# First output slot of the adapter product: weight staging, last channel pair and matmul order reworked across all engines

A Trainium2 kernel in raw Bass, reviewed for correctness before it was run.

## The reference

~~~python
import numpy as np
import jax
import jax.numpy as jnp
def _softmax(x, axis=-1):
    return jax.nn.softmax(x, axis=axis)
def _gelu(x):
    return jax.nn.gelu(x, approximate=True)
def _silu(x):
    return jax.nn.silu(x)
def _sigmoid(x):
    return jax.nn.sigmoid(x)
def _layernorm(x, axis=-1, eps=1e-05):
    m = jnp.mean(x, axis=axis, keepdims=True)
    v = jnp.var(x, axis=axis, keepdims=True)
    return (x - m) / jnp.sqrt(v + eps)
def _scatter_add(tgt, idx, src, axis=0):
    return tgt.at[idx].add(src)
def _segment_sum(src, seg, n):
    return jax.ops.segment_sum(src, seg, n)
kernel_name = 'mk_cond_resid_d2_seqx_r4_3362b5'
def setup_inputs(seed: int=0):
    np.random.seed(seed)
    _w = jnp.asarray
    def _rec_inputs():
        import jax
        import jax.numpy as jnp
        _rk = jax.random.key(seed)
        x = -0.0003929 + 0.9999 * jax.random.normal(jax.random.fold_in(_rk, 1), (32, 64, 1024), jnp.float32)
        _lenS = 64 - jax.random.randint(jax.random.fold_in(_rk, 7), (32,), 0, max(1, 64 // 4) + 1, jnp.int32)
        _lenS2 = 64 - jax.random.randint(jax.random.fold_in(_rk, 8), (32,), 0, max(1, 64 // 4) + 1, jnp.int32)
        itok_B_8_3872 = jax.random.randint(jax.random.fold_in(_rk, 11), (32,), 8, 3873, jnp.int32)
        itok_B_3_7 = jax.random.randint(jax.random.fold_in(_rk, 12), (32,), 3, 8, jnp.int32)
        return (x, itok_B_8_3872, itok_B_3_7)
    x, itok_B_8_3872, itok_B_3_7 = _rec_inputs()
    def _L0_cond_setup():
        import math
        import jax, jax.numpy as jnp
        import numpy as np
        H, N, B, L = (64, 64, 16, 1024)
        DT_MIN, DT_MAX = (0.001, 0.1)
        def _get_kernel(log_dt, C, log_A_real, A_imag, length):
            Cc = C[..., 0] + 1j * C[..., 1]
            dt = jnp.exp(log_dt)
            A = -jnp.exp(log_A_real) + 1j * A_imag
            dtA = A * dt[:, None]
            P = dtA[:, :, None] * jnp.arange(length, dtype=jnp.float32)
            Cs = Cc * (jnp.exp(dtA) - 1.0) / A
            K = 2.0 * jnp.einsum('hn,hnl->hl', Cs, jnp.exp(P)).real
            return K
        key = jax.random.key(seed)
        ks = jax.random.split(key, 6)
        u = jax.random.normal(ks[0], (B, H, L), dtype=jnp.float32)
        length = jax.random.randint(ks[1], (B,), 0, L)
        log_dt = jax.random.uniform(ks[2], (H,), dtype=jnp.float32) * (math.log(DT_MAX) - math.log(DT_MIN)) + math.log(DT_MIN)
        C = jax.random.normal(ks[3], (H, N, 2), dtype=jnp.float32)
        log_A_real = jnp.log(0.5 * jnp.ones((H, N), dtype=jnp.float32))
        A_imag = math.pi * jnp.broadcast_to(jnp.arange(N, dtype=jnp.float32), (H, N))
        D = jax.random.normal(ks[4], (H,), dtype=jnp.float32)
        return {'u': u, 'length': length, 'log_dt': log_dt, 'C': C, 'log_A_real': log_A_real, 'A_imag': A_imag, 'D': D}
    _L0_cond_all = _L0_cond_setup()
    _L0_cond_in = {k: v for k, v in _L0_cond_all.items() if k in ('log_dt', 'C', 'log_A_real', 'A_imag', 'D')}
    del _L0_cond_all
    def _L1_cond_setup():
        import jax, jax.numpy as jnp
        import numpy as np
        MAX_LORAS, OUT, IN = (8, 1024, 1024)
        B, S = (4, 512)
        key = jax.random.key(seed)
        k1, k2, k3 = jax.random.split(key, 3)
        x = jax.random.normal(k1, (B, S, IN), dtype=jnp.float32)
        weight = jax.random.normal(k2, (MAX_LORAS, OUT, IN), dtype=jnp.float32) * 0.02
        adapter_ids = jax.random.randint(k3, (B,), 0, MAX_LORAS, dtype=jnp.int32)
        return {'x': x, 'weight': weight, 'adapter_ids': adapter_ids}
    _L1_cond_all = _L1_cond_setup()
    _L1_cond_in = {k: v for k, v in _L1_cond_all.items() if k in ('weight',)}
    del _L1_cond_all
    return {'x': x, 'itok_B_8_3872': itok_B_8_3872, 'itok_B_3_7': itok_B_3_7, 'L0_cond_log_dt': _L0_cond_in['log_dt'], 'L0_cond_C': _L0_cond_in['C'], 'L0_cond_log_A_real': _L0_cond_in['log_A_real'], 'L0_cond_A_imag': _L0_cond_in['A_imag'], 'L0_cond_D': _L0_cond_in['D'], 'L1_cond_weight': _L1_cond_in['weight']}
def reference(x, itok_B_8_3872, itok_B_3_7, L0_cond_log_dt, L0_cond_C, L0_cond_log_A_real, L0_cond_A_imag, L0_cond_D, L1_cond_weight):
    import jax
    import jax.numpy as jnp
    def _L0_cond_ref(u, length, log_dt, C, log_A_real, A_imag, D):
        import math
        import jax, jax.numpy as jnp
        import numpy as np
        H, N, B, L = (64, 64, 16, 1024)
        DT_MIN, DT_MAX = (0.001, 0.1)
        def _get_kernel(log_dt, C, log_A_real, A_imag, length):
            Cc = C[..., 0] + 1j * C[..., 1]
            dt = jnp.exp(log_dt)
            A = -jnp.exp(log_A_real) + 1j * A_imag
            dtA = A * dt[:, None]
            P = dtA[:, :, None] * jnp.arange(length, dtype=jnp.float32)
            Cs = Cc * (jnp.exp(dtA) - 1.0) / A
            K = 2.0 * jnp.einsum('hn,hnl->hl', Cs, jnp.exp(P)).real
            return K
        Bq, Hq, Lq = u.shape
        mask = (jnp.arange(Lq) < length[:, None]).astype(u.dtype)
        u_m = u * mask[:, None, :]
        kernel = _get_kernel(log_dt, C, log_A_real, A_imag, Lq)
        n = 2 * Lq
        k_f = jnp.fft.rfft(kernel, n=n)
        u_f = jnp.fft.rfft(u_m, n=n)
        y = jnp.fft.irfft(u_f * k_f, n=n)[..., :Lq]
        y = y + u_m * D[:, None]
        return y * mask[:, None, :]
    def _L1_cond_ref(x, weight, adapter_ids):
        import jax, jax.numpy as jnp
        import numpy as np
        MAX_LORAS, OUT, IN = (8, 1024, 1024)
        B, S = (4, 512)
        w = weight[adapter_ids]
        return jnp.einsum('bsi,boi->bso', x, w)
    x = x + _L0_cond_ref(x, itok_B_8_3872, L0_cond_log_dt, L0_cond_C, L0_cond_log_A_real, L0_cond_A_imag, L0_cond_D)
    x = x + _L1_cond_ref(x, L1_cond_weight, itok_B_3_7)
    return x
_drawn_inputs = setup_inputs
def setup_inputs(seed=0):
    import zlib
    import numpy as np
    out = dict(_drawn_inputs(seed))
    spreads = {'L0_cond_log_A_real': (-0.6931471824645996, 0.2)}
    factors = {}
    for name, (base, spread) in spreads.items():
        noise = np.random.default_rng([zlib.crc32(name.encode()), seed]).standard_normal(out[name].shape)
        drawn = base * np.exp(spread * noise) if base else spread * noise
        out[name] = jnp.asarray(drawn.astype(out[name].dtype))
    for name, factor in factors.items():
        out[name] = (out[name] * factor).astype(out[name].dtype)
    return out
~~~

## The kernel before

This version passed the check below.

Parts that the change does not touch are left out, as marked.

~~~python
import math
from contextlib import ExitStack
import concourse.bass as bass
from concourse import mybir
class Chain:
    def __init__(self, engine, semaphore):
        self.engine, self.semaphore, self.base, self.n = engine, semaphore, 0, 0
    def turn(self, base):
        self.base, self.n = base, 0
    def mark(self, instruction):
        self.n += 1
        instruction.then_inc(self.semaphore, 1)
    def link(self, instruction):
        self.mark(instruction)
        self.engine.wait_ge(self.semaphore, self.base + self.n)
def ssm_conv_then_adapter_kernel(nc, x_in, control_in, params_in, w_in, out):
    f32, f32r, f16, i32 = mybir.dt.float32, mybir.dt.float32r, mybir.dt.float16, mybir.dt.int32
    ALU = mybir.AluOpType
    ACT = mybir.ActivationFunctionType
    AX = mybir.AxisListType.X
    P = 128
    B, H, L = out.shape
    N = P // 2
    NA = w_in.shape[0]
    NB = L // P
    COL = NB * B
    GH = 8
    NG = H // GH
    NPAIR = GH // 2
    S = 32
    KROW = L + P
    COPIES = 32
    RUN = P // COPIES
    Q = 4
    CQ = NB // Q
    SLOTS = (B + NA) // 2
    SURE = B // 2
    POS = 2 * (SLOTS + 1)
    FIELDS = 8
    F_B0, F_B1, F_FIRST, F_ADAPTER, F_TWO, F_ACTIVE, F_NUMBER, F_ODD = range(FIELDS)
    EARLY_QUARTERS = (2, 5)
    WARM_START, WARM_MIDDLE = 26, 12
    PEEL = 4
    HALF = L // 2
    SCALED = 3
    INV_2PI = 1.0 / (2.0 * math.pi)
    TWO_PI_HI = 6.28125
    TWO_PI_LO = 2.0 * math.pi - TWO_PI_HI
    PI_BELOW = 3.141592
    TWO_PI = 2.0 * math.pi
    HALF_BELOW = PI_BELOW / TWO_PI
    LOG2E = 1.0 / math.log(2.0)
    LN2_HI = 0.693359375
    LN2_LO = math.log(2.0) - LN2_HI
    ctx = ExitStack()
    with ctx:
        def sem(name):
            return ctx.enter_context(nc.semaphore(name))
        def tile(where, name, shape, dt=f32):
            return where.enter_context(nc.sbuf_tensor(name, shape, dt))
        z = tile(ctx, "z", [P, H, COL])
        z_group = z[:, :, :].rearrange("p (g h) n -> p g (h n)", g=NG)
        z_pair = z[:, :, :].rearrange("p (k e) n -> p k e n", e=2)
        z_hcb = z[:, :, :].rearrange("p h (c b) -> p c h b", c=NB)
        mask = tile(ctx, "mask", [P, NB, B])
        ident = tile(ctx, "ident", [P, P])
        table = tile(ctx, "table", [1, (SLOTS + 1) * FIELDS], i32)
        with ExitStack() as early:
            tile(early, "lower_quarters_of_w_hi", [P, NB // 2, L])
            w_raw_early = tile(early, "w_raw_early", [P, NB // 2, L])
        w_hi = tile(ctx, "w_hi", [P, NB, L], f32r)
        with ExitStack() as early:
            skip_row = tile(early, "skip_row", [P, GH])
            k_scaled = tile(early, "k_scaled", [S, GH, S])
            ones = tile(early, "ones", [P, P])
            scratch = tile(early, "scratch", [P, 10 * H])
            magnitude = tile(early, "magnitude", [P, NPAIR, 2 * COL])
            tile(early, "rest_of_lower_quarters_of_w_lo", [P, NB // 2 * L - GH * S - GH - P - 10 * H - NPAIR * 2 * COL])
            x16 = tile(early, "x16", [P, 2, 2, GH * COL], f16)
        w_lo = tile(ctx, "w_lo", [P, NB, L], f32r)
        with ExitStack() as early:
            mag = tile(early, "mag", [P, 2, H, S])
            phase = tile(early, "phase", [P, 2, GH, S])
            turns = tile(early, "turns", [P, 2, GH, S], i32)
            sine = tile(early, "sine", [P, 2, GH, S])
            factor = tile(early, "factor", [P, 2, GH, S])
            swapped = tile(early, "swapped", [P, GH, S])
            left = tile(early, "left", [P, GH, S])
            k_tile = tile(early, "k_tile", [S, GH, S, 2], f16)
            ctl = tile(early, "ctl", [P, 1024])
        w_raw = tile(ctx, "w_raw", [P, NB, L])
        def raw(s, q):
            if isinstance(s, int) and s == 0 and q < 2:
                return w_raw_early[:, CQ * (1 - q):CQ * (2 - q), :]
            return w_raw[:, CQ * q:CQ * (q + 1), :]
        with ExitStack() as early:
            strips = tile(early, "strips", [P, NPAIR, 2, L])
            mid = tile(early, "mid", [P, 2, 2, COL])
            small = tile(early, "small", [P, 38 * H])
        strips16 = strips[:, :, :, :].bitcast(f16).rearrange("p k e (d m two) -> p k e two d m", two=2, d=NB)
        z_hi = tile(ctx, "z_hi", [P, 2, NB, P], f32r)
        z_lo = tile(ctx, "z_lo", [P, 2, NB, P], f32r)
        o_tile = tile(ctx, "o_tile", [P, 2, L])
        taken = [0]
        def small_tile(n, dt=f32, parts=P):
            v = small[0:parts, taken[0]:taken[0] + n]
            taken[0] += n
            assert taken[0] <= 38 * H
            return v if dt == f32 else v.bitcast(dt)
        params = small_tile(6 * H)
        exponent = params[:, 0:2 * H]
# ... lines 112 to 148 left out
        at = [0]
        def ctl_tile(n, dt=f32, parts=B):
            v = ctl[0:parts, at[0]:at[0] + n]
            at[0] += n
# ... lines 153 to 174 left out
        banks = [ctx.enter_context(nc.psum_tensor(f"bank{i}", [P, 512], f32)) for i in range(8)]
# ... lines 176 to 180 left out
        k_row = nc.dram_tensor("k_row", [H, KROW], f32, kind="Internal")
        k_rows = k_row[:, P:KROW].rearrange("(g h) (a b) -> g a h b", g=NG, a=S)
        k_dram = nc.dram_tensor("k_padded", [H, COPIES, KROW], f32, kind="Internal")
# ... lines 184 to 189 left out
        consts = sem("consts")
        dve_step, pool_step = sem("dve_step"), sem("pool_step")
        dre_ready = sem("dre_ready")
        e_ready = sem("e_ready")
# ... lines 194 to 196 left out
        coef_ready = sem("coef_ready")
        least_ready, slots_placed = sem("least_ready"), sem("slots_placed")
        table_rows, table_ready = sem("table_rows"), sem("table_ready")
        angle_step = sem("angle_step")
        angle_ready, sine_ready = sem("angle_ready"), sem("sine_ready")
        factor_ready, swap_ready = sem("factor_ready"), sem("swap_ready")
        left_ready = sem("left_ready")
        skip_ready = sem("skip_ready")
# ... lines 205 to 208 left out
        k_made, k_scaled_ready = sem("k_made"), sem("k_scaled_ready")
        k_hi_ready, k_out = sem("k_hi_ready"), sem("k_out")
        k_stored, k_copied = sem("k_stored"), sem("k_copied")
        first_copied = [sem(f"first_copied{k}") for k in range(NPAIR)]
        zeros_ready, zeros_stored = sem("zeros_ready"), sem("zeros_stored")
        strip_in = [[sem(f"strip_in{k}_{e}") for e in range(2)] for k in range(NPAIR)]
        conv_done = sem("conv_done")
        masked = sem("masked")
        added, added_last = sem("added"), sem("added_last")
        early_hi_ready, early_lo_ready = sem("early_hi_ready"), sem("early_lo_ready")
        raw_in = [sem(f"raw_in{q}") for q in range(Q)]
        diag_ready = sem("diag_ready")
        w_hi_ready, w_lo_ready = sem("w_hi_ready"), sem("w_lo_ready")
        w_used = sem("w_used")
        z_hi_ready, z_lo_ready = sem("z_hi_ready"), sem("z_lo_ready")
        out_act, out_dve = sem("out_act"), sem("out_dve")
        stored = [sem("stored0"), sem("stored1")]
        all_stored = sem("all_stored")
        NCONST = 17
        block = ctx.enter_context(nc.Block())
        def field(engine, s, f, top):
            return engine.value_load(table[0:1, bass.ds(s * FIELDS + f, 1)], min_val=0, max_val=top)
        def slot_loop(engine, body):
            for s in range(1, PEEL):
                body(s, s % 2, s // 2)
            with engine.Fori(PEEL // 2, SURE // 2) as t:
                for par in range(2):
                    body(2 * t + par, par, t)
            with engine.Fori(SURE // 2, SLOTS // 2) as t:
                for par in range(2):
                    active = field(engine, 2 * t + par, F_ACTIVE, 1)
                    with engine.If(active == 1):
                        body(2 * t + par, par, t)
        def last_slot(engine, body):
            but_two = engine.value_load(table[0:1, SLOTS * FIELDS + F_NUMBER:SLOTS * FIELDS + F_NUMBER + 1],
                                  min_val=SURE - 2, max_val=SLOTS - 2)
            odd = field(engine, SLOTS, F_ODD, 1)
            with engine.If(odd == 1):
# ... lines 247 to 250 left out
        def _(sp):
# ... lines 252 to 260 left out
            def copy_rows(g):
                sp.wait_ge(k_stored, 16 * (g + 1))
                sp.dma_start(k_dram[g * GH:(g + 1) * GH].rearrange("h q n -> q h n"),
                             k_row[g * GH:(g + 1) * GH].unsqueeze(0).to_broadcast([COPIES, GH, KROW])
                             ).then_inc(k_copied, 16)
            def copy_first_rows(k):
                sp.wait_ge(k_stored, 16)
                sp.dma_start(k_dram[2 * k:2 * k + 2].rearrange("h q n -> q h n"),
                             k_row[2 * k:2 * k + 2].unsqueeze(0).to_broadcast([COPIES, 2, KROW])
                             ).then_inc(first_copied[k], 16)
            def load_strips(g, k):
                if g == 0:
                    sp.wait_ge(first_copied[k], 16)
                else:
                    sp.wait_ge(conv_done, (g - 1) * NPAIR + k + 1)
                for e in range(2):
                    sp.dma_start(strips[:, k, e, :], strip_source(g * GH + 2 * k + e)).then_inc(strip_in[k][e], 16)
            def load_weights(s, adapter, q):
                if not (isinstance(s, int) and s == 0):
                    sp.wait_ge(w_lo_ready, Q * (s - 1) + q + 1)
                sp.dma_start(raw(s, q).rearrange("p c n -> p (c n)"),
                             w_in[bass.ds(adapter, 1), q].rearrange("o p n -> (o p) n")
                             ).then_inc(raw_in[q], 16)
            sp.wait_ge(zeros_stored, 16)
            for k in range(NPAIR):
                copy_first_rows(k)
            for g in range(NG - 1):
                if g > 0:
                    sp.wait_ge(k_copied, 16 * g)
                for k in range(NPAIR):
                    load_strips(g, k)
                    if k == 1:
                        copy_rows(g + 1)
                if g in EARLY_QUARTERS:
                    if g == EARLY_QUARTERS[0]:
                        sp.wait_ge(least_ready, 1)
                        first_adapter = sp.value_load(least_adapter[0:1, 0:1], min_val=0, max_val=NA - 1)
                    load_weights(0, first_adapter, EARLY_QUARTERS.index(g))
            sp.wait_ge(k_copied, 16 * (NG - 1))
            for k in range(NPAIR):
                load_strips(NG - 1, k)
            sp.wait_ge(table_ready, 1)
            for q in (2, 3):
                load_weights(0, first_adapter, q)
            def weights_ahead(s):
                first = field(sp, s, F_FIRST, 1)
                adapter = field(sp, s, F_ADAPTER, NA - 1)
                with sp.If(first == 1):
                    for q in range(Q):
                        load_weights(s, adapter, q)
                with sp.Else():
                    for q in range(Q):
                        sp.wait_ge(raw_in[q], 16 * s)
                        sp.sem_inc(raw_in[q], 16)
            def store_slot(s, par):
# ... lines 316 to 319 left out
                sp.wait_ge(out_dve, s + 1)
                sp.dma_start(out[bass.ds(b0, 1)].rearrange("o h n -> (o h) n"),
                             o_tile[0:H, par, :]).then_inc(stored[par], 16)
                sp.dma_start(out[bass.ds(b1, 1)].rearrange("o h n -> (o h) n"),
                             o_tile[H:P, par, :], cond=two == 1).then_inc(stored[par], 16)
            def slot(s, par, t):
                weights_ahead(s + 1)
                store_slot(s - 1, 1 - par)
# ... lines 328 to 337 left out
        def _(pool):
# ... lines 339 to 371 left out
            PER = 2
            def left_factor(g):
                chain.turn(base + PER * g)
                pool.wait_ge(factor_ready, g + 1)
                if not (isinstance(g, int) and g == 0):
                    pool.wait_ge(k_made, g)
                nc.gpsimd.tensor_copy(skip_row[0:1, :], d_row[0:1, bass.ds(g * GH, GH)]).then_inc(skip_ready, 1)
                chain.link(nc.gpsimd.tensor_tensor(left[:, :, :], factor[:, 0, :, :],
                                                   alpha[:, bass.ds(g * GH, GH)].unsqueeze(2).to_broadcast([P, GH, S]),
                                                   ALU.mult))
                pool.wait_ge(swap_ready, 2 * (g + 1))
                chain.link(nc.gpsimd.tensor_tensor(swapped[:, :, :], swapped[:, :, :],
                                                   beta[:, bass.ds(g * GH, GH)].unsqueeze(2).to_broadcast([P, GH, S]),
                                                   ALU.mult))
                nc.gpsimd.tensor_tensor(left[:, :, :], left[:, :, :], swapped[:, :, :], ALU.add).then_inc(left_ready, 1)
            def add_masked(g, pairs=range(NPAIR)):
                pool.wait_ge(x_loaded, g + 1)
                for k in pairs:
                    n = g * NPAIR + k
                    pool.wait_ge(masked, 2 * (n + 1))
                    nc.gpsimd.tensor_tensor(z_pair[:, bass.ds(n, 1)].rearrange("p o e n -> p (o e n)"),
                                            z_pair[:, bass.ds(n, 1)].rearrange("p o e n -> p (o e n)"),
                                            mid[:, k % 2, :, :].rearrange("p e n -> p (e n)"), ALU.add).then_inc(added, 1)
            left_factor(0)
            left_factor(1)
            left_factor(2)
            add_masked(0, [0, 1])
            with pool.Fori(1, NG - 2) as g:
                left_factor(g + 2)
                add_masked(g - 1, [2, 3])
                add_masked(g, [0, 1])
            add_masked(NG - 3, [2, 3])
            def add_identity(s, quarters=range(Q)):
                for q in quarters:
                    pool.wait_ge(raw_in[q], 16 * (s + 1))
                    for c in range(CQ * q, CQ * (q + 1)):
                        diagonal = raw(s, q)[:, c - CQ * q, c * P:(c + 1) * P]
                        nc.gpsimd.tensor_tensor(diagonal, diagonal,
                                                ident[:, :], ALU.add).then_inc(diag_ready, 1)
            add_masked(NG - 2, [0])
            add_identity(0, [0, 1])
            add_masked(NG - 2, [1, 2, 3])
            add_masked(NG - 1, [0, 1, 2])
            add_identity(0, [2, 3])
            def slot(s):
                first = field(pool, s, F_FIRST, 1)
                with pool.If(first == 1):
                    add_identity(s)
                with pool.Else():
                    pool.wait_ge(diag_ready, NB * s)
                    pool.sem_inc(diag_ready, NB)
            pool.wait_ge(table_ready, 1)
            with pool.Fori(1, SLOTS) as s:
                slot(s)
        @block.scalar
        def _(act):
            def scaled_magnitudes(g):
                for h in range(g * GH, (g + 1) * GH):
                    last = nc.scalar.activation(mag[:, :, h, :], power.rearrange("p (e s) -> p e s", e=2), ACT.Exp,
                                                scale=dre[:, h:h + 1])
                last.then_inc(mag_ready, 1)
            def rest_of_magnitudes():
                act.wait_ge(e_ready, 1)
# ... lines 435 to 441 left out
            def sines(g):
                act.wait_ge(angle_ready, g + 1)
                if not (isinstance(g, int) and g == 0):
                    act.wait_ge(factor_ready, g)
                nc.scalar.activation(sine[:, :, :, :].rearrange("p e h s -> p (e h s)"),
                                     phase[:, :, :, :].rearrange("p e h s -> p (e h s)"),
                                     ACT.Sin, bias=halfpi, scale=TWO_PI).then_inc(sine_ready, 1)
            def exchange(g):
                act.wait_ge(factor_ready, g + 1)
                if not (isinstance(g, int) and g == 0):
                    act.wait_ge(left_ready, g)
# ... lines 453 to 471 left out
            def x_high(g):
# ... lines 473 to 475 left out
                nc.scalar.activation(x16[:, bass.ds(g % 2, 1), 0, :].rearrange("p o n -> p (o n)"),
                                     z_group[:, bass.ds(g, 1), :].rearrange("p o n -> p (o n)"), ACT.Copy,
                                     scale=x_scale[:, bass.ds(g, 1)]).then_inc(x_hi_ready, 1)
            sines(0)
            act.wait_ge(zeros_ready, 1)
# ... lines 481 to 506 left out
            sum_x(3)
            with act.Fori(4, NG) as g:
                sines(g)
                exchange(g)
                x_high(g - 1)
                k_high(g)
                store_k(g)
                sum_x(g)
            x_high(NG - 1)
            def split_high(s, quarters=range(Q)):
                for q in quarters:
                    act.wait_ge(diag_ready, NB * s + CQ * (q + 1))
                    if not (isinstance(s, int) and s == 0):
                        act.wait_ge(w_used, Q * (s - 1) + q + 1)
                    elif q >= 2:
                        act.wait_ge(w_lo_ready, Q - q)
                    cs = slice(CQ * q, CQ * (q + 1))
                    nc.scalar.copy(w_hi[:, cs, :].rearrange("p c n -> p (c n)"),
                                   raw(s, q).rearrange("p c n -> p (c n)")).then_inc(w_hi_ready, 1)
            def high_parts(b, par, channels, done):
                for j in range(2):
                    nc.scalar.copy(z_hi[:, par, :, j * H + channels.start:j * H + channels.stop],
                                   z_hcb[:, :, channels, bass.ds(b[j], 1)].rearrange("p c h o -> p c (h o)")
                                   ).then_inc(done, 1)
            def gather_high(s, par):
                b = [field(act, s, f, B - 1) for f in (F_B0, F_B1)]
                if not (isinstance(s, int) and s < 2):
                    act.wait_ge(w_used, Q * (s - 1))
                high_parts(b, par, slice(0, H), z_hi_ready)
            def finish(s, par, t):
                act.wait_ge(w_used, Q * (s + 1))
                if not (isinstance(t, int) and t == 0):
                    act.wait_ge(stored[par], 32 * t)
                nc.scalar.copy(o_tile[:, par, 0:HALF], slot_ps[par][0][:, :]).then_inc(out_act, 1)
            def slot(s, par, t):
                gather_high(s, par)
                first = field(act, s, F_FIRST, 1)
                with act.If(first == 1):
                    split_high(s)
                with act.Else():
                    act.wait_ge(w_hi_ready, Q * s)
                    act.sem_inc(w_hi_ready, Q)
                finish(s - 1, 1 - par, t - 1 + par)
            def finish_last(m, par):
                act.wait_ge(w_used, Q * (m + 2))
                act.wait_ge(stored[par], 16 * (m + (1 - par)))
                nc.scalar.copy(o_tile[:, par, 0:HALF], slot_ps[par][0][:, :]).then_inc(out_act, 1)
            split_high(0, [0, 1])
            act.wait_ge(table_ready, 1)
            first_slot = [field(act, 0, f, B - 1) for f in (F_B0, F_B1)]
            act.wait_ge(added, (NG - 1) * NPAIR)
            act.wait_ge(conv_done, (NG - 1) * NPAIR + 2)
            high_parts(first_slot, 0, slice(0, H - GH), early_hi_ready)
            act.wait_ge(added, NG * NPAIR - 1)
            act.wait_ge(added_last, 1)
            high_parts(first_slot, 0, slice(H - GH, H), z_hi_ready)
            split_high(0, [2, 3])
            slot_loop(act, slot)
            last_slot(act, finish_last)
        @block.vector
        def _(dve):
            v = nc.vector
            chain = Chain(dve, dve_step)
            link = chain.link
            steps = Chain(dve, angle_step)
            scale_chain = Chain(dve, scale_step)
            def expm1_parts(x, n):
# ... lines 574 to 581 left out
                link(v.tensor_scalar(scale2[:, 0:n], k, 127.0, float(1 << 23), ALU.add, ALU.mult))
            def reduce_angle(r, k, x, limits, last):
                link(v.tensor_scalar(k, x, INV_2PI, None, ALU.mult))
                link(v.scalar_tensor_tensor(x, k, -TWO_PI_HI, x, ALU.mult, ALU.add))
                link(v.scalar_tensor_tensor(r, k, -TWO_PI_LO, x, ALU.mult, ALU.add))
                last(v.tensor_scalar(r, r, *limits, ALU.max, ALU.min))
            v.memset(mid[0:H, 0, 0, 0:P], 0.0).then_inc(zeros_ready, 1)
            dve.wait_ge(params_loaded, 16)
            expm1_parts(exponent, 2 * H)
# ... lines 591 to 610 left out
            def factors(g):
                dve.wait_ge(sine_ready, g + 1)
                dve.wait_ge(mag_ready, min(g, SCALED) + 1 if isinstance(g, int) else SCALED + 1)
                if not (isinstance(g, int) and g == 0):
                    dve.wait_ge(k_made, g)
                v.tensor_tensor(factor[:, :, :, :], sine[:, :, :, :], mag[:, :, bass.ds(g * GH, GH), :],
                                ALU.mult).then_inc(factor_ready, 1)
            def k_scaled_out(g):
                dve.wait_ge(k_made, g + 1)
# ... lines 620 to 643 left out
            def x_low(g):
                dve.wait_ge(x_hi_ready, g + 1)
                buffer = x16[:, bass.ds(g % 2, 1), :, :].rearrange("p o e n -> p (o e) n")
                v.scalar_tensor_tensor(buffer[:, 1, :], z_group[:, bass.ds(g, 1), :].rearrange("p o n -> p (o n)"),
                                       x_scale[:, bass.ds(g, 1)], buffer[:, 0, :],
                                       ALU.mult, ALU.subtract).then_inc(x_lo_ready, 1)
            def mask_pair(g, k):
                n = g * NPAIR + k
                dve.wait_ge(conv_done, n + 1)
# ... lines 653 to 691 left out
            link(v.tensor_tensor(crossed, e_ri, turned, ALU.mult))
            v.tensor_tensor(alpha, product[:, 0:H], product[:, H:2 * H], ALU.subtract).then_inc(coef_ready, 1)
            v.tensor_tensor(beta, crossed[:, 0:H], crossed[:, H:2 * H], ALU.add).then_inc(coef_ready, 1)
            factors(0)
# ... lines 696 to 750 left out
            link(v.tensor_scalar(ids, ids, 0.0, NA - 1.0, ALU.max, ALU.min))
            v.tensor_reduce(least_adapter, ids[0:1, 0:B], AX, ALU.min).then_inc(least_ready, 1)
            with dve.Fori(2, NG - 3) as g:
                turn(g)
# ... lines 755 to 791 left out
            link(v.tensor_copy(out_t[:, F_ACTIVE, :], there[:, 0, :]))
            link(v.tensor_scalar(out_t[:, F_NUMBER, ns - 1:ns], number, -2.0, None, ALU.add))
            link(v.tensor_scalar(out_t[:, F_ODD, ns - 1:ns], number, 0.5, -0.25, ALU.mult, ALU.add))
            link(v.tensor_copy(odd, out_t[:, F_ODD, ns - 1:ns]))
            link(v.scalar_tensor_tensor(out_t[:, F_ODD, ns - 1:ns], odd, -2.0, number, ALU.mult, ALU.add))
            v.memset(table[0:1, 6:7], 0).then_inc(table_ready, 1)
            def split_low(s, q):
                dve.wait_ge(w_hi_ready, Q * s + q + 1)
                cs = slice(CQ * q, CQ * (q + 1))
                v.tensor_tensor(w_lo[:, cs, :], raw(s, q), w_hi[:, cs, :].bitcast(f32),
                                ALU.subtract).then_inc(w_lo_ready, 1)
            def low_parts(b, par, channels, done):
                for j in range(2):
                    v.tensor_tensor(z_lo[:, par, :, j * H + channels.start:j * H + channels.stop],
                                    z_hcb[:, :, channels, bass.ds(b[j], 1)].rearrange("p c h o -> p c (h o)"),
                                    z_hi[:, par, :, j * H + channels.start:j * H + channels.stop].bitcast(f32),
                                    ALU.subtract).then_inc(done, 1)
            def gather_low(s, par):
                b = [field(dve, s, f, B - 1) for f in (F_B0, F_B1)]
                dve.wait_ge(z_hi_ready, 2 * (s + 1))
                low_parts(b, par, slice(0, H), z_lo_ready)
            def finish(s, par, t):
                dve.wait_ge(w_used, Q * (s + 1))
                if not (isinstance(t, int) and t == 0):
                    dve.wait_ge(stored[par], 32 * t)
                v.tensor_copy(o_tile[:, par, HALF:L], slot_ps[par][1][:, :]).then_inc(out_dve, 1)
            def slot(s, par, t):
                gather_low(s, par)
                first = field(dve, s, F_FIRST, 1)
                with dve.If(first == 1):
                    for q in range(Q):
                        split_low(s, q)
                with dve.Else():
                    dve.wait_ge(w_lo_ready, Q * s)
                    dve.sem_inc(w_lo_ready, Q)
                finish(s - 1, 1 - par, t - 1 + par)
            def finish_last(m, par):
                dve.wait_ge(w_used, Q * (m + 2))
                dve.wait_ge(stored[par], 16 * (m + (1 - par)))
                v.tensor_copy(o_tile[:, par, HALF:L], slot_ps[par][1][:, :]).then_inc(out_dve, 1)
            mask_pair(NG - 2, 2)
            split_low(0, 0)
            mask_pair(NG - 2, 3)
            split_low(0, 1)
            mask_pair(NG - 1, 0)
            mask_pair(NG - 1, 1)
            first_slot = [field(dve, 0, f, B - 1) for f in (F_B0, F_B1)]
            dve.wait_ge(early_hi_ready, 2)
            low_parts(first_slot, 0, slice(0, H - GH), early_lo_ready)
            mask_pair(NG - 1, 2)
            mask_pair(NG - 1, NPAIR - 1)
            dve.wait_ge(masked, 2 * NG * NPAIR)
            dve.wait_ge(x_loaded, NG)
            last_pair = z_pair[:, H // 2 - 1, :, :].rearrange("p e n -> p (e n)")
            v.tensor_tensor(last_pair, last_pair, mid[:, (NPAIR - 1) % 2, :, :].rearrange("p e n -> p (e n)"),
                            ALU.add).then_inc(added_last, 1)
            dve.wait_ge(z_hi_ready, 2)
            low_parts(first_slot, 0, slice(H - GH, H), z_lo_ready)
            for q in (2, 3):
                split_low(0, q)
            slot_loop(dve, slot)
            last_slot(dve, finish_last)
        @block.tensor
        def _(pe):
            mm = nc.tensor.matmul
            def k_rows_made(g):
                pe.wait_ge(left_ready, g + 1)
                pe.wait_ge(skip_ready, g + 1)
                if not (isinstance(g, int) and g == 0):
                    pe.wait_ge(k_scaled_ready, g)
                for i in range(GH):
                    mm(k_ps[0:S, i * S:(i + 1) * S], left[:, i, :], factor[:, 1, i, :], start=(i == 0), stop=False)
                last = mm(k_ps[0:S, 0:GH * S].rearrange("a (h b) -> a h b", b=S)[:, :, 0], corner, skip_row[:, :],
                          start=False, stop=True)
                last.then_inc(k_made, 1)
            def convolve(g, k):
                if k == 0:
                    pe.wait_ge(x_lo_ready, g + 1)
                if not (isinstance(g, int) and g == 0):
                    pe.wait_ge(masked, 2 * ((g - 1) * NPAIR + k + 1))
                for e in range(2):
                    pe.wait_ge(strip_in[k][e], 16 * (g + 1))
                    col = (2 * k + e) * COL
                    for d in range(NB):
                        for k_part, x_part in ((0, 0), (0, 1), (1, 0)):
                            last = mm(conv_ps[k][:, e * COL + d * B:(e + 1) * COL], strips16[:, k, e, k_part, d, :],
                                      x16[:, bass.ds(g % 2, 1), x_part, col:col + (NB - d) * B].rearrange("p o n -> p (o n)"),
                                      start=(d == 0 and k_part == x_part), stop=(d == NB - 1 and k_part == 1))
                last.then_inc(conv_done, 1)
            def sum_x_bound(g):
                pe.wait_ge(x_sums_ready, NPAIR * (g + 1))
                if not (isinstance(g, int) and g == 0):
                    pe.wait_ge(x_scale_ready, g)
                mm(x_bound_ps, ones[:, :], x_sums, start=True, stop=True).then_inc(x_bound_summed, 1)
            pe.wait_ge(consts, NCONST + 1)
            sum_x_bound(0)
            pe.wait_ge(bound_ready, 1)
            mm(k_bound_ps, ones[:, :], c_over_a[:, 0:H], start=True, stop=True).then_inc(k_bound_summed, 1)
            k_rows_made(0)
            for _ in range(WARM_START):
                mm(banks[5][:, 0:P], ones[:, :], ones[:, :], start=True, stop=True)
            k_rows_made(1)
            convolve(0, 0)
# ... lines 895 to 899 left out
            sum_x_bound(2)
            with pe.Fori(1, NG - 2) as g:
                convolve(g, 0)
                k_rows_made(g + 2)
# ... lines 904 to 907 left out
            for k in range(3):
                convolve(NG - 2, k)
            pe.wait_ge(slots_placed, 1)
            for f in range(3):
                last = mm(table_ps[0:1, f * POS:(f + 1) * POS], values[:, f:f + 1], match, start=True, stop=True)
            last.then_inc(table_rows, 1)
            convolve(NG - 2, 3)
            for k in range(NPAIR):
                convolve(NG - 1, k)
            def slot(s, par, t):
                pe.wait_ge(z_lo_ready, 2 * (s + 1))
                if not (isinstance(s, int) and s < 2):
                    pe.wait_ge(out_act, s - 1)
                    pe.wait_ge(out_dve, s - 1)
                for q in range(Q):
                    pe.wait_ge(w_lo_ready, Q * s + q + 1)
                    for c in range(CQ * q, CQ * (q + 1)):
                        for left_, right in ((z_hi, w_hi), (z_hi, w_lo), (z_lo, w_hi)):
                            for half in range(2):
                                last = mm(slot_ps[par][half][:, :], left_[:, par, c, :],
                                          right[:, c, half * HALF:(half + 1) * HALF],
                                          start=(c == 0 and left_ is z_hi and right is w_hi),
                                          stop=(c == NB - 1 and left_ is z_lo))
                    last.then_inc(w_used, 1)
            pe.wait_ge(w_hi_ready, 1)
            pe.wait_ge(table_ready, 1)
            for _ in range(WARM_MIDDLE):
                mm(banks[5][:, :], w_hi[:, 0, 0:P], w_hi[:, 0, 0:HALF], start=True, stop=True)
            pe.wait_ge(masked, 2 * NG * NPAIR)
            pe.wait_ge(early_lo_ready, 2)
            slot(0, 0, 0)
            slot_loop(pe, slot)
def kernel(**inputs):
    import numpy as np
    import concourse.bacc as bacc
    from concourse import mybir as mb
    from concourse.bass_utils import run_bass_kernel_spmd
    x = np.asarray(inputs["x"])
    B, H, L = x.shape
    P, GH, Q = 128, 8, 4
    NB = L // P
# ... lines 949 to 952 left out
    NA = w.shape[0]
    arrays = {
        "x": x.reshape(B, H // GH, GH, NB, P).transpose(1, 4, 2, 3, 0).reshape(H // GH, P, GH * NB * B),
        "control": np.concatenate([np.tile(lens, (P, 1)), np.tile(ids, (P, 1)), np.tile(ids, P // B)[:, None]], 1),
        "params": np.concatenate([np.tile(log_dt, (P, 1)), *(np.tile(m.T, (2, 1)) for m in (log_a, a_imag, c[..., 0], c[..., 1])),
                                  np.tile(d, (P, 1))], 1),
        "w": w.reshape(NA, L, Q, NB // Q, P).transpose(0, 2, 4, 3, 1).reshape(NA, Q, P, NB // Q * L),
    }
    arrays = {k: np.ascontiguousarray(v) for k, v in arrays.items()}
    nc = bacc.Bacc("TRN2", target_bir_lowering=False, num_devices=1)
    args = [nc.dram_tensor(f"in_{k}", v.shape, mb.dt.from_np(v.dtype), kind="ExternalInput").ap() for k, v in arrays.items()]
    out = nc.dram_tensor("out", (B, H, L), mb.dt.float32, kind="ExternalOutput").ap()
# ... lines 965 to 967 left out
~~~

## The change

The change drops the separate early staging area and loads all four quarters of the first adapter's weights into `w_raw` once the early tiles underneath are finished. The last channel pair of the first slot takes a short path: DVE adds only the two needed batch columns into `last_pair_first_slot`, then forms their high and low parts itself, while the full in-place add of that pair follows. On the tensor engine a new `first_slot` interleaves products with `w_hi` ahead of products with `w_lo`, so matmuls can start as soon as each high quarter exists. The middle warm-up matmuls are removed.

~~~diff
--- before.py
+++ after.py
@@ -37,10 +37,9 @@
     SURE = B // 2
     POS = 2 * (SLOTS + 1)
     FIELDS = 8
     F_B0, F_B1, F_FIRST, F_ADAPTER, F_TWO, F_ACTIVE, F_NUMBER, F_ODD = range(FIELDS)
-    EARLY_QUARTERS = (2, 5)
-    WARM_START, WARM_MIDDLE = 26, 12
+    WARM_START = 26
     PEEL = 4
     HALF = L // 2
     SCALED = 3
     INV_2PI = 1.0 / (2.0 * math.pi)
@@ -64,11 +63,9 @@
         z_hcb = z[:, :, :].rearrange("p h (c b) -> p c h b", c=NB)
         mask = tile(ctx, "mask", [P, NB, B])
         ident = tile(ctx, "ident", [P, P])
         table = tile(ctx, "table", [1, (SLOTS + 1) * FIELDS], i32)
-        with ExitStack() as early:
-            tile(early, "lower_quarters_of_w_hi", [P, NB // 2, L])
-            w_raw_early = tile(early, "w_raw_early", [P, NB // 2, L])
+        last_pair_first_slot = tile(ctx, "last_pair_first_slot", [P, 2, NB, 2])
         w_hi = tile(ctx, "w_hi", [P, NB, L], f32r)
         with ExitStack() as early:
             skip_row = tile(early, "skip_row", [P, GH])
             k_scaled = tile(early, "k_scaled", [S, GH, S])
@@ -88,11 +85,9 @@
             left = tile(early, "left", [P, GH, S])
             k_tile = tile(early, "k_tile", [S, GH, S, 2], f16)
             ctl = tile(early, "ctl", [P, 1024])
         w_raw = tile(ctx, "w_raw", [P, NB, L])
-        def raw(s, q):
-            if isinstance(s, int) and s == 0 and q < 2:
-                return w_raw_early[:, CQ * (1 - q):CQ * (2 - q), :]
+        def raw(q):
             return w_raw[:, CQ * q:CQ * (q + 1), :]
         with ExitStack() as early:
             strips = tile(early, "strips", [P, NPAIR, 2, L])
             mid = tile(early, "mid", [P, 2, 2, COL])
@@ -214,8 +209,9 @@
         strip_in = [[sem(f"strip_in{k}_{e}") for e in range(2)] for k in range(NPAIR)]
         conv_done = sem("conv_done")
         masked = sem("masked")
         added, added_last = sem("added"), sem("added_last")
+        last_hi_ready, last_lo_ready = sem("last_hi_ready"), sem("last_lo_ready")
         early_hi_ready, early_lo_ready = sem("early_hi_ready"), sem("early_lo_ready")
         raw_in = [sem(f"raw_in{q}") for q in range(Q)]
         diag_ready = sem("diag_ready")
         w_hi_ready, w_lo_ready = sem("w_hi_ready"), sem("w_lo_ready")
@@ -277,9 +273,9 @@
                     sp.dma_start(strips[:, k, e, :], strip_source(g * GH + 2 * k + e)).then_inc(strip_in[k][e], 16)
             def load_weights(s, adapter, q):
                 if not (isinstance(s, int) and s == 0):
                     sp.wait_ge(w_lo_ready, Q * (s - 1) + q + 1)
-                sp.dma_start(raw(s, q).rearrange("p c n -> p (c n)"),
+                sp.dma_start(raw(q).rearrange("p c n -> p (c n)"),
                              w_in[bass.ds(adapter, 1), q].rearrange("o p n -> (o p) n")
                              ).then_inc(raw_in[q], 16)
             sp.wait_ge(zeros_stored, 16)
             for k in range(NPAIR):
@@ -290,18 +286,16 @@
                 for k in range(NPAIR):
                     load_strips(g, k)
                     if k == 1:
                         copy_rows(g + 1)
-                if g in EARLY_QUARTERS:
-                    if g == EARLY_QUARTERS[0]:
-                        sp.wait_ge(least_ready, 1)
-                        first_adapter = sp.value_load(least_adapter[0:1, 0:1], min_val=0, max_val=NA - 1)
-                    load_weights(0, first_adapter, EARLY_QUARTERS.index(g))
             sp.wait_ge(k_copied, 16 * (NG - 1))
             for k in range(NPAIR):
                 load_strips(NG - 1, k)
+            sp.wait_ge(least_ready, 1)
+            first_adapter = sp.value_load(least_adapter[0:1, 0:1], min_val=0, max_val=NA - 1)
+            sp.wait_ge(factor_ready, NG)
             sp.wait_ge(table_ready, 1)
-            for q in (2, 3):
+            for q in range(Q):
                 load_weights(0, first_adapter, q)
             def weights_ahead(s):
                 first = field(sp, s, F_FIRST, 1)
                 adapter = field(sp, s, F_ADAPTER, NA - 1)
@@ -404,16 +398,14 @@
             def add_identity(s, quarters=range(Q)):
                 for q in quarters:
                     pool.wait_ge(raw_in[q], 16 * (s + 1))
                     for c in range(CQ * q, CQ * (q + 1)):
-                        diagonal = raw(s, q)[:, c - CQ * q, c * P:(c + 1) * P]
+                        diagonal = raw(q)[:, c - CQ * q, c * P:(c + 1) * P]
                         nc.gpsimd.tensor_tensor(diagonal, diagonal,
                                                 ident[:, :], ALU.add).then_inc(diag_ready, 1)
-            add_masked(NG - 2, [0])
-            add_identity(0, [0, 1])
-            add_masked(NG - 2, [1, 2, 3])
+            add_masked(NG - 2)
             add_masked(NG - 1, [0, 1, 2])
-            add_identity(0, [2, 3])
+            add_identity(0)
             def slot(s):
                 first = field(pool, s, F_FIRST, 1)
                 with pool.If(first == 1):
                     add_identity(s)
@@ -517,13 +509,11 @@
                 for q in quarters:
                     act.wait_ge(diag_ready, NB * s + CQ * (q + 1))
                     if not (isinstance(s, int) and s == 0):
                         act.wait_ge(w_used, Q * (s - 1) + q + 1)
-                    elif q >= 2:
-                        act.wait_ge(w_lo_ready, Q - q)
                     cs = slice(CQ * q, CQ * (q + 1))
                     nc.scalar.copy(w_hi[:, cs, :].rearrange("p c n -> p (c n)"),
-                                   raw(s, q).rearrange("p c n -> p (c n)")).then_inc(w_hi_ready, 1)
+                                   raw(q).rearrange("p c n -> p (c n)")).then_inc(w_hi_ready, 1)
             def high_parts(b, par, channels, done):
                 for j in range(2):
                     nc.scalar.copy(z_hi[:, par, :, j * H + channels.start:j * H + channels.stop],
                                    z_hcb[:, :, channels, bass.ds(b[j], 1)].rearrange("p c h o -> p c (h o)")
@@ -550,18 +540,17 @@
             def finish_last(m, par):
                 act.wait_ge(w_used, Q * (m + 2))
                 act.wait_ge(stored[par], 16 * (m + (1 - par)))
                 nc.scalar.copy(o_tile[:, par, 0:HALF], slot_ps[par][0][:, :]).then_inc(out_act, 1)
-            split_high(0, [0, 1])
             act.wait_ge(table_ready, 1)
             first_slot = [field(act, 0, f, B - 1) for f in (F_B0, F_B1)]
             act.wait_ge(added, (NG - 1) * NPAIR)
             act.wait_ge(conv_done, (NG - 1) * NPAIR + 2)
             high_parts(first_slot, 0, slice(0, H - GH), early_hi_ready)
             act.wait_ge(added, NG * NPAIR - 1)
+            high_parts(first_slot, 0, slice(H - GH, H - 2), z_hi_ready)
+            split_high(0)
             act.wait_ge(added_last, 1)
-            high_parts(first_slot, 0, slice(H - GH, H), z_hi_ready)
-            split_high(0, [2, 3])
             slot_loop(act, slot)
             last_slot(act, finish_last)
         @block.vector
         def _(dve):
@@ -797,9 +786,9 @@
             v.memset(table[0:1, 6:7], 0).then_inc(table_ready, 1)
             def split_low(s, q):
                 dve.wait_ge(w_hi_ready, Q * s + q + 1)
                 cs = slice(CQ * q, CQ * (q + 1))
-                v.tensor_tensor(w_lo[:, cs, :], raw(s, q), w_hi[:, cs, :].bitcast(f32),
+                v.tensor_tensor(w_lo[:, cs, :], raw(q), w_hi[:, cs, :].bitcast(f32),
                                 ALU.subtract).then_inc(w_lo_ready, 1)
             def low_parts(b, par, channels, done):
                 for j in range(2):
                     v.tensor_tensor(z_lo[:, par, :, j * H + channels.start:j * H + channels.stop],
@@ -829,26 +818,37 @@
                 dve.wait_ge(w_used, Q * (m + 2))
                 dve.wait_ge(stored[par], 16 * (m + (1 - par)))
                 v.tensor_copy(o_tile[:, par, HALF:L], slot_ps[par][1][:, :]).then_inc(out_dve, 1)
             mask_pair(NG - 2, 2)
-            split_low(0, 0)
             mask_pair(NG - 2, 3)
-            split_low(0, 1)
             mask_pair(NG - 1, 0)
             mask_pair(NG - 1, 1)
             first_slot = [field(dve, 0, f, B - 1) for f in (F_B0, F_B1)]
             dve.wait_ge(early_hi_ready, 2)
+            mask_pair(NG - 1, 2)
             low_parts(first_slot, 0, slice(0, H - GH), early_lo_ready)
-            mask_pair(NG - 1, 2)
+            dve.wait_ge(z_hi_ready, 2)
+            low_parts(first_slot, 0, slice(H - GH, H - 2), z_lo_ready)
             mask_pair(NG - 1, NPAIR - 1)
             dve.wait_ge(masked, 2 * NG * NPAIR)
             dve.wait_ge(x_loaded, NG)
+            last_mid = mid[:, (NPAIR - 1) % 2, :, :]
+            for j in range(2):
+                chain.mark(v.tensor_tensor(last_pair_first_slot[:, j, :, :].unsqueeze(3),
+                                           z_hcb[:, :, H - 2:H, bass.ds(first_slot[j], 1)],
+                                           last_mid.rearrange("p e (c b) -> p c e b", c=NB)[:, :, :, bass.ds(first_slot[j], 1)],
+                                           ALU.add))
+            dve.wait_ge(dve_step, chain.n)
+            def last_pair_of(part):
+                return part[:, 0, :, :].rearrange("p c (j h) -> p j c h", j=2)[:, :, :, H - 2:H]
+            v.tensor_copy(last_pair_of(z_hi), last_pair_first_slot[:, :, :, :]).then_inc(last_hi_ready, 1)
+            dve.wait_ge(last_hi_ready, 1)
+            v.tensor_tensor(last_pair_of(z_lo), last_pair_first_slot[:, :, :, :], last_pair_of(z_hi).bitcast(f32),
+                            ALU.subtract).then_inc(last_lo_ready, 1)
             last_pair = z_pair[:, H // 2 - 1, :, :].rearrange("p e n -> p (e n)")
-            v.tensor_tensor(last_pair, last_pair, mid[:, (NPAIR - 1) % 2, :, :].rearrange("p e n -> p (e n)"),
+            v.tensor_tensor(last_pair, last_pair, last_mid.rearrange("p e n -> p (e n)"),
                             ALU.add).then_inc(added_last, 1)
-            dve.wait_ge(z_hi_ready, 2)
-            low_parts(first_slot, 0, slice(H - GH, H), z_lo_ready)
-            for q in (2, 3):
+            for q in range(Q):
                 split_low(0, q)
             slot_loop(dve, slot)
             last_slot(dve, finish_last)
         @block.tensor
@@ -913,8 +913,31 @@
             last.then_inc(table_rows, 1)
             convolve(NG - 2, 3)
             for k in range(NPAIR):
                 convolve(NG - 1, k)
+            def first_slot():
+                def products(q, parts, start=False, stop=False):
+                    for c in range(CQ * q, CQ * (q + 1)):
+                        for left_, right in parts:
+                            for half in range(2):
+                                last = mm(slot_ps[0][half][:, :], left_[:, 0, c, :], right[:, c, half * HALF:(half + 1) * HALF],
+                                          start=(start and c == CQ * q and left_ is z_hi),
+                                          stop=(stop and c == CQ * (q + 1) - 1))
+                    return last
+                def with_high(q, start=False):
+                    pe.wait_ge(w_hi_ready, q + 1)
+                    products(q, ((z_hi, w_hi), (z_lo, w_hi)), start=start)
+                def with_low(q, stop=False):
+                    pe.wait_ge(w_lo_ready, q + 1)
+                    products(q, ((z_hi, w_lo),), stop=stop).then_inc(w_used, 1)
+                with_high(0, start=True)
+                with_high(1)
+                with_low(0)
+                with_high(2)
+                with_low(1)
+                with_high(3)
+                with_low(2)
+                with_low(3, stop=True)
             def slot(s, par, t):
                 pe.wait_ge(z_lo_ready, 2 * (s + 1))
                 if not (isinstance(s, int) and s < 2):
                     pe.wait_ge(out_act, s - 1)
@@ -928,15 +951,14 @@
                                           right[:, c, half * HALF:(half + 1) * HALF],
                                           start=(c == 0 and left_ is z_hi and right is w_hi),
                                           stop=(c == NB - 1 and left_ is z_lo))
                     last.then_inc(w_used, 1)
-            pe.wait_ge(w_hi_ready, 1)
             pe.wait_ge(table_ready, 1)
-            for _ in range(WARM_MIDDLE):
-                mm(banks[5][:, :], w_hi[:, 0, 0:P], w_hi[:, 0, 0:HALF], start=True, stop=True)
             pe.wait_ge(masked, 2 * NG * NPAIR)
             pe.wait_ge(early_lo_ready, 2)
-            slot(0, 0, 0)
+            pe.wait_ge(z_lo_ready, 2)
+            pe.wait_ge(last_lo_ready, 1)
+            first_slot()
             slot_loop(pe, slot)
 def kernel(**inputs):
     import numpy as np
     import concourse.bacc as bacc
~~~

## The check

The check is the build for the chip, then a run in the instruction-level simulator with its race detector on. The run must end, and the outputs must be finite and agree with the reference within bounds. The ways it can end:

A. it passes
B. a data race: two accesses to the same memory (SBUF, PSUM or DRAM) that nothing orders, a PSUM bank conflict among them
C. a semaphore race: a wait that different increments can meet, or an increment or clear that is not ordered with a wait and can change what the wait sees
D. deadlock or hang: instructions wait on each other for ever, whether the build finds the cycle, the simulator stops, or the run times out
E. NaN or inf turns up in an output or on the way
F. wrong values: finite, but they differ from the reference by more than the check allows
G. a read of memory that was never written or still holds another tile's data, or an access out of bounds
H. the build refuses the kernel: no space, an operand or instruction that the hardware rules do not allow, or a check of the builder such as low-precision accumulation
I. the chip stops the program with an error

## The review, before the run

Sizes used: NB=8, Q=4, CQ=2, NG=8, NPAIR=4, H=64, COL=256.

**`w_raw` over early tiles.** Each quarter is 8 KiB.
- Quarters 0 and 1 cover `mag`, 16 KiB, last read by `factors(7)`. SP now has `sp.wait_ge(factor_ready, NG)` before loading.
- Quarter 2 covers `phase`, `turns`, `sine` and `factor`. Quarter 3 covers `swapped`, `left`, `k_tile` and `ctl`. Both are closed as before: `k_copied` at 16*7 follows `k_stored` at 16*8, hence the whole K chain. `table_ready` closes `ctl`.
- `first_adapter` is read by SP before SP issues the quarter 3 load. If `least_adapter` lies in `ctl`, SP program order covers it. Its allocation is not shown.

**`w_hi`.** Nothing is laid over it now, so removing the `elif q >= 2` wait is right. The first write needs no release.

**`w_lo`.** Quarters 2 and 3 lie over `x16`. `split_low(0, q)` now follows `mask_pair(NG - 1, NPAIR - 1)`, which waits for `conv_done` 32, so every convolution has finished reading.

**z_hi and z_lo over strips.** Parity 0 of `z_hi` is `strips[0][0]`, and of `z_lo` is `strips[1][0]`. ACT waits for `conv_done` 30 before its first write. DVE writes the last pair after `conv_done` 32.
- Channels 0–56, 56–62 and 62–64 are each written once for both j, in both tiles, so no unwritten column reaches a matmul.

**Waits in a circle?**
- `early_hi_ready` needs `added` 28 and `conv_done` 30, both reachable after `mask_pair(NG - 2, 3)`.
- `z_hi_ready` 2 needs `added` 31, so Pool must add pair 30. `mask_pair(NG - 1, 2)` now precedes that DVE wait, and Pool no longer has weight work between the adds.
- ACT's `split_high(0)` before `added_last` is harmless: DVE's `added_last` does not depend on it.

**The DVE short path.** `mid[:, 1]` is guarded by `masked` 64, and z by `x_loaded`.
- The two adds mark `dve_step`, and `dve.wait_ge(dve_step, chain.n)` follows. This omits `chain.base`, so it is correct only if that chain was never turned. DVE has separate `steps` and `scale_chain` objects for other sequences, which suggests base 0.
- `last_hi_ready` orders the `z_hi` write before the `z_lo` subtraction.
- The layout `(j h)` matches `j * H + channel`; `(c b)` in `mid` matches `z_hcb`. Operands have at most three free dimensions.
- The later in-place add covers only channels 62–63. ACT waits for `added_last` before `gather_high(1)`, and DVE's next read follows `z_hi_ready` 4.

**PE order and counts.** PE waits for `masked` 64, `early_lo_ready` 2, `z_lo_ready` 2 and `last_lo_ready` 1.
- Each bank sees start once, at c=0 with (`z_hi`, `w_hi`). Stop falls at c=7 of `with_low(3)`.
- All 8×3 products per half are issued.
- `w_used` reaches q+1 only after `with_low(q)`, which follows `with_high(q)`. Thus `split_high(1, q)`, waiting for `w_used` q+1, cannot overwrite a live quarter. `split_low(1, q)` inherits that through `w_hi_ready`.
- The total stays 4, so `finish(0)` and later slots count as before. The Trainium skill's TensorE page says matmuls complete in program order, which supports one increment per quarter.

**PSUM.** Convolution and table readers are closed by `masked` and `table_ready`. K readers precede the ACT and DVE parts already waited for.

**Space.** Visible tiles sum to 212,768 bytes per partition after adding 128. The skill's SBUF page gives about 208 KiB usable, so it fits with little to spare, barring hidden allocations.

**Numerics.** Only accumulation order changes. The DVE copy into f32r replaces an ACT copy, and the residual is formed by subtracting the stored value.

The least trusted place is `dve.wait_ge(dve_step, chain.n)`, followed by the late read of `least_adapter` and the thin space margin.

A 85%, B 5%, C 1%, D 2%, E 1%, F 2%, G 1%, H 3%, I 0%.

Forecast: A.

## The result

The version passed the check.

## An earlier try

An earlier version of this change failed with a data race:

~~~text
RaceCondition: Single-core race (core 0)
READ(z) without proper synchronization with prior op WRITE(z) which is DVE instruction #287, but this READ is only synchronized with DVE instructions through #276.
Prior Instruction I-3387 : DVE TensorTensor out=[dt.float32@z_set+15872:[[16384, 128], [1, 512]]] in=[dt.float32@z_set+15872:[[16384, 128], [1, 512]], dt.float32@mid_set+512:[[1024, 128], [1, 512]]] op=AluOpType.add  update:S[added_last]++1
Current Instruction I-1975 : ACT TensorCopy out=[dt.float32r@z_hi_set+1024:[[2048, 128], [128, 8], [1, 64]]] in=[dt.float32@z_set:R[Activation_tmp_1978][[16384, 128], [32, 8], [256, 64]]]  update:S[z_hi_ready]++1
~~~

From that version to this one:

~~~diff
--- before.py
+++ after.py
@@ -543,18 +543,19 @@
                 nc.scalar.copy(o_tile[:, par, 0:HALF], slot_ps[par][0][:, :]).then_inc(out_act, 1)
             act.wait_ge(table_ready, 1)
             first_slot = [field(act, 0, f, B - 1) for f in (F_B0, F_B1)]
             act.wait_ge(added, (NG - 1) * NPAIR)
             act.wait_ge(conv_done, (NG - 1) * NPAIR + 2)
             high_parts(first_slot, 0, slice(0, H - GH), early_hi_ready)
             act.wait_ge(added, NG * NPAIR - 1)
             high_parts(first_slot, 0, slice(H - GH, H - 2), z_hi_ready)
             split_high(0)
+            act.wait_ge(added_last, 1)
             slot_loop(act, slot)
             last_slot(act, finish_last)
         @block.vector
         def _(dve):
             v = nc.vector
             chain = Chain(dve, dve_step)
             link = chain.link
             steps = Chain(dve, angle_step)
             scale_chain = Chain(dve, scale_step)
~~~

## Why

**The late in-place add of the last pair.** The earlier try decides this place. Its DVE write starts at `z_set+15872`. With COL=256 that is channel 62, and 512 elements cover channels 62 and 63, which is `last_pair`. The ACT read has pattern `[32, 8], [256, 64]`, one batch column over all 64 channels. It writes `z_hi_set+1024`, which is parity 1, j=0, in `gather_high`.

That points to `slot_loop`'s first body, s=1:
- `gather_high` skips its `w_used` wait for s<2; at s=1 that wait would be for 0, since no earlier slot uses parity 1.
- The other parity-1 slots wait for PE to finish slot 1 at the earliest. That needs `z_lo_ready` 4, and DVE raises it to 4 only after the add in its program order.

In the earlier try, ACT passed from `split_high(0)` straight into `slot_loop`. Its waits there reach DVE through `added` 31, hence `masked` 62, but not through the add. The only printed difference is `act.wait_ge(added_last, 1)` before `slot_loop(act, slot)`, and the version with it passes.

That line also serves DVE. `gather_low(1)` waits for `z_hi_ready` 4, which ACT can reach only after `added_last`.

**The short path beside the gather.** ACT now copies `slice(H - GH, H - 2)`, channels 56 to 61, and DVE adds channels 62 and 63 in `z`. The bytes are disjoint. The two are also ordered: DVE waits for `z_hi_ready` 2, which ACT's two copies raise, before it reaches its adds. Had the slice still ended at H, ACT would have read channels 62 and 63 before the in-place add, and DVE's later copy would have replaced those columns of `z_hi`. Not run.

Two DVE instructions read what the short path itself has just written, and each has a wait: `dve.wait_ge(dve_step, chain.n)` before the copy, and `dve.wait_ge(last_hi_ready, 1)` before the subtraction. The first wait leaves out `chain.base`, so it is exact only if that base is 0.

**The order on DVE.** `mask_pair(NG - 1, 2)` stands before `dve.wait_ge(z_hi_ready, 2)`. ACT raises `z_hi_ready` only after `act.wait_ge(added, NG * NPAIR - 1)`, and Pool's 31st `added` needs `masked` 62 from that `mask_pair`. If the `mask_pair` stood after the wait, DVE would wait for ACT, ACT for Pool, and Pool for DVE. Not run.

**`w_raw` over early tiles.** Quarters 0 and 1 cover `mag`. SP waits `sp.wait_ge(factor_ready, NG)`, so all eight `factors` have read it. The earlier `k_copied` wait may already imply this through the K chain, but parts of that chain are left out and no run drops the line. Whether it is needed stays open.

**The matmul group.** `start=(start and c == CQ * q and left_ is z_hi)` is true once per bank, at c=0. The Trainium skill's PSUM page says that a starting matmul clears the written bits of the whole bank in the quadrants it touches and overwrites its output. Without `left_ is z_hi`, the (`z_lo`, `w_hi`) product at c=0 would therefore replace the main product. Not run.

**Releasing the weights.** `w_used` is raised in `with_low(q)`, which follows `with_high(q)` on PE. ACT may then overwrite quarter q of `w_hi`, and DVE writes `w_lo` only behind ACT. Raised in `with_high(q)` instead, it would let both be rewritten while `with_low(q)` still needs `w_lo`. Not run.

**Not settled.** The bodies of `mask_pair`, `store_k` and `k_high`, and the place of `least_adapter`, are left out. For these only the pass speaks.

## On a chip

The pass does not show that the chip's rounding of a DVE copy into `z_hi`, a float32r tile, matches the simulator's. The code is partly robust to this, since it subtracts the stored `z_hi` value when it forms `z_lo`. Beyond that, the point rests on nothing shown.

## The review in hindsight

The forecast of A was right. The deciding step was "ACT waits for `added_last` before `gather_high(1)`, and DVE's next read follows `z_hi_ready` 4." That is exactly the edge whose absence made the earlier try race, and the review named both readers it protects.

The `z_hi_ready` circle was also closed correctly, by noting that `mask_pair(NG - 1, 2)` now precedes the DVE wait.

One real flaw is the weighting. The review named `dve.wait_ge(dve_step, chain.n)` as the place of least trust and gave the order through `added_last` one sentence. It did not say why slot 1 is the exposed slot: it is the first to use parity 1, so its `gather_high` waits for no earlier slot's `w_used`. The code shows that, and it is why ACT needs a wait of its own for the late add.

On `factor_ready`, the review treated SP's new wait as what closes `mag`. It did not ask whether the K chain already does so through `k_copied`. This does not affect the verdict.

## What to carry to other kernels

When a fast path takes a few columns of a buffer and the full update is moved later, list every later reader of the full buffer and find the wait that reaches the late write. The earlier try ordered the fast path, but not the next slot's gather over all channels. Look first at peeled trips that skip a steady-state wait, since a later trip may be ordered by a wait that the first one lacks.
